# Keeping the tensor engine busy with filler matmuls, moving small weight loads to the sync queue, and reordering scalar and vector prologue work

A Trainium2 kernel in raw Bass, reviewed for correctness before it was run.

## The reference

~~~python
import numpy as np
import jax
import jax.numpy as jnp
def _softmax(x, axis=-1):
    return jax.nn.softmax(x, axis=axis)
def _gelu(x):
    return jax.nn.gelu(x, approximate=True)
def _silu(x):
    return jax.nn.silu(x)
def _sigmoid(x):
    return jax.nn.sigmoid(x)
def _layernorm(x, axis=-1, eps=1e-05):
    m = jnp.mean(x, axis=axis, keepdims=True)
    v = jnp.var(x, axis=axis, keepdims=True)
    return (x - m) / jnp.sqrt(v + eps)
def _scatter_add(tgt, idx, src, axis=0):
    return tgt.at[idx].add(src)
def _segment_sum(src, seg, n):
    return jax.ops.segment_sum(src, seg, n)
kernel_name = 'mk_conv_preact_d1_conv_nchw128_r4_500d5d'
def setup_inputs(seed: int=0):
    np.random.seed(seed)
    _w = jnp.asarray
    def _rec_inputs():
        import jax
        import jax.numpy as jnp
        _gk = jax.random.key(seed)
        x = 7.22e-05 + 1 * jax.random.normal(jax.random.fold_in(_gk, 1), (16, 32, 16, 16), jnp.float32)
        return x
    x = _rec_inputs()
    def _L0_conv_setup():
        import jax, jax.numpy as jnp
        import numpy as np
        from jax import lax
        K = 4
        OUT_PLANES = 32
        TEMPERATURE = 30.0
        key = jax.random.key(seed)
        ks = jax.random.split(key, 5)
        in_planes, k = (32, 3)
        he_std = float(np.sqrt(2.0)) * (in_planes * k * k) ** (-0.5)
        return {'x': jax.random.normal(ks[0], (16, in_planes, 16, 16), jnp.float32), 'weight': jax.random.normal(ks[1], (K * OUT_PLANES, in_planes, k, k), jnp.float32) * he_std, 'bias': jax.random.normal(ks[2], (K * OUT_PLANES,), jnp.float32) * 0.01, 'se_w1': jax.random.normal(ks[3], (33, in_planes), jnp.float32) * (2.0 / 33) ** 0.5, 'se_w2': jax.random.normal(ks[4], (K, 33), jnp.float32) * (2.0 / K) ** 0.5, 'se_b2': jnp.zeros((K,), jnp.float32)}
    _L0_conv_all = _L0_conv_setup()
    _L0_conv_in = {k: v for k, v in _L0_conv_all.items() if k in ('weight', 'bias', 'se_w1', 'se_w2', 'se_b2')}
    del _L0_conv_all
    return {'x': x, 'L0_conv_weight': _L0_conv_in['weight'], 'L0_conv_bias': _L0_conv_in['bias'], 'L0_conv_se_w1': _L0_conv_in['se_w1'], 'L0_conv_se_w2': _L0_conv_in['se_w2'], 'L0_conv_se_b2': _L0_conv_in['se_b2']}
def reference(x, L0_conv_weight, L0_conv_bias, L0_conv_se_w1, L0_conv_se_w2, L0_conv_se_b2):
    import jax
    import jax.numpy as jnp
    def _L0_conv_ref(x, weight, bias, se_w1, se_w2, se_b2):
        import jax, jax.numpy as jnp
        import numpy as np
        from jax import lax
        K = 4
        OUT_PLANES = 32
        TEMPERATURE = 30.0
        B = x.shape[0]
        pooled = x.mean(axis=(2, 3))
        h = jax.nn.relu(pooled @ se_w1.T)
        logits = h @ se_w2.T + se_b2
        attn = jax.nn.softmax(logits / TEMPERATURE, axis=1)
        y = lax.conv_general_dilated(x, weight, window_strides=(1, 1), padding=[(1, 1), (1, 1)], dimension_numbers=('NCHW', 'OIHW', 'NCHW'))
        y = y + bias[None, :, None, None]
        Ho, Wo = (y.shape[2], y.shape[3])
        y = y.reshape(B, K, OUT_PLANES, Ho, Wo)
        return jnp.einsum('bk,bkohw->bohw', attn, y)
    def _gn(v, G=32, eps=1e-05):
        B_, C_, H_, W_ = v.shape
        g = v.reshape(B_, G, C_ // G, H_, W_)
        m = jnp.mean(g, axis=(2, 3, 4), keepdims=True)
        s = jnp.var(g, axis=(2, 3, 4), keepdims=True)
        return ((g - m) / jnp.sqrt(s + eps)).reshape(v.shape)
    def _ln_c(v, eps=1e-06):
        m = jnp.mean(v, axis=1, keepdims=True)
        s = jnp.var(v, axis=1, keepdims=True)
        return (v - m) / jnp.sqrt(s + eps)
    def _ln_t(v, eps=1e-05):
        m = jnp.mean(v, axis=-1, keepdims=True)
        s = jnp.var(v, axis=-1, keepdims=True)
        return (v - m) / jnp.sqrt(s + eps)
    def _to_tokens(v):
        B_, C_, H_, W_ = v.shape
        return v.reshape(B_, C_, H_ * W_).transpose(0, 2, 1)
    def _from_tokens(t, like):
        B_, C_, H_, W_ = like.shape
        return t.transpose(0, 2, 1).reshape(B_, C_, H_, W_)
    x = x + _L0_conv_ref(_gn(x), L0_conv_weight, L0_conv_bias, L0_conv_se_w1, L0_conv_se_w2, L0_conv_se_b2)
    return x
_drawn_inputs = setup_inputs
def setup_inputs(seed=0):
    import zlib
    import numpy as np
    out = dict(_drawn_inputs(seed))
    spreads = {'L0_conv_se_b2': (0.0, 0.8)}
    factors = {'L0_conv_bias': 8.0}
    for name, (base, spread) in spreads.items():
        noise = np.random.default_rng([zlib.crc32(name.encode()), seed]).standard_normal(out[name].shape)
        drawn = base * np.exp(spread * noise) if base else spread * noise
        out[name] = jnp.asarray(drawn.astype(out[name].dtype))
    for name, factor in factors.items():
        out[name] = (out[name] * factor).astype(out[name].dtype)
    return out
~~~

## The kernel before

This version passed the check below.

~~~python
from contextlib import ExitStack
import concourse.bass as bass
from concourse import mybir
F32 = mybir.dt.float32
ALU = mybir.AluOpType
ACT = mybir.ActivationFunctionType
AX_X = mybir.AxisListType.X
GN_EPS = 1e-5
TEMPERATURE = 30.0
def repeat(ap, axis, n):
    longer = ap.unsqueeze(axis)
    shape = list(longer.shape)
    shape[axis] = n
    return longer.broadcast_to(shape)
def preact_dynamic_conv(nc: bass.Bass, x, weight, bias, se_w1, se_w2, se_b2, out):
    B, C, H, W = x.shape
    KO, _, KH, KW = weight.shape
    HID = se_w1.shape[0]
    K = se_w2.shape[0]
    O = KO // K
    PIX = H * W
    P = 128
    QUADS = P // C
    ROUNDS = B // QUADS
    STACK = KH * C
    PADW = W + 2
    HALVES = 2
    BH = B // HALVES
    assert C == 32 and O == 32 and KO == P and KH == 3 and KW == 3 and P % C == 0 and HID < 63
    x_nat_dram = x.rearrange("(g j) c h w -> (j c) g (h w)", g=ROUNDS)
    out_dram = out.rearrange("(g j) c h w -> (j c) g (h w)", g=ROUNDS)
    x_chan_dram = x.rearrange("b c h w -> c b (h w)")
    w_dram = weight.rearrange("n c kh kw -> n (c kh kw)")
    ctx = ExitStack()
    with ctx:
        def sb(name, shape):
            return ctx.enter_context(nc.sbuf_tensor(name, shape, F32))
        def pb(name, shape):
            return ctx.enter_context(nc.psum_tensor(name, shape, F32))
        def sem(name):
            return ctx.enter_context(nc.semaphore(name))
        x_nat = sb("x_nat", [P, ROUNDS, PIX])
        x_raw = sb("x_raw", [STACK, B, PIX])
        x_pad = sb("x_pad", [P, B, H, PADW])
        y_sb = sb("y_sb", [P, ROUNDS, PIX])
        w_raw = sb("w_raw", [P, C * KH * KW])
        bias_col = sb("bias_col", [P, 1])
        w1_rep = sb("w1_rep", [HID, QUADS, C])
        w2_ext = sb("w2_ext", [K, HID + 1])
        ident = sb("ident", [P, P])
        diag_c = sb("diag_c", [P, C])
        in_quad = sb("in_quad", [P, QUADS])
        pick_chan = sb("pick_chan", [P, STACK])
        expert_rows = sb("expert_rows", [K, P])
        ones = sb("ones", [HID + 1, P])
        minus_half = sb("minus_half", [P, ROUNDS])
        w_stack = sb("w_stack", [P, KW, P])
        w1_t = sb("w1_t", [P, HID])
        w2_t = sb("w2_t", [HID + 1, P])
        bn_raw = sb("bn_raw", [P, ROUNDS, 6])
        x_sum = sb("x_sum", [P, ROUNDS])
        MEAN, RSTD, NBIAS = range(3)
        stat = sb("stat", [P, 3, ROUNDS])
        resid_mean = sb("resid_mean", [P, ROUNDS])
        mean_by_quad = sb("mean_by_quad", [P, ROUNDS, QUADS])
        pooled_by_quad = sb("pooled_by_quad", [P, ROUNDS, QUADS])
        stat_by_quad = sb("stat_by_quad", [P, 3, ROUNDS, QUADS])
        stat_rep = sb("stat_rep", [STACK, 3, B])
        hidden = sb("hidden", [HID + 1, B])
        hidden_w2 = sb("hidden_w2", [HID + 1, K, B])
        top = sb("top", [P, B])
        below_top = sb("below_top", [P, K + 1, B])
        e_all = sb("e_all", [P, K + 1, B])
        e_sum = sb("e_sum", [P, B])
        e_rsum = sb("e_rsum", [P, ROUNDS, QUADS])
        e_rsum_quad = sb("e_rsum_quad", [P, ROUNDS, QUADS])
        out_scale = sb("out_scale", [P, ROUNDS])
        attn_diag = sb("attn_diag", [P, B, O])
        mixed = sb("mixed", [P, KW, B, O])
        mix_ps = pb("mix_ps", [P, KW, 512])
        conv_ps = pb("conv_ps", [P, ROUNDS, 512])
        logit_ps = pb("logit_ps", [P, 512])
        w1t_ps = conv_ps[:, 0, 0:HID]
        hidden_ps = conv_ps[0:HID, 0, 64:64 + B]
        w2t_ps = conv_ps[0:HID + 1, 1, 0:P]
        stat_ps = conv_ps[0:STACK, 2, 0:3 * B]
        logits = logit_ps[:, 0:(K + 1) * B]
        nat_in = [sem(f"nat_in{h}") for h in range(HALVES)]
        raw_in = [sem(f"raw_in{h}") for h in range(HALVES)]
        w1_in = sem("w1_in")
        w2_in = sem("w2_in")
        w_in = sem("w_in")
        bias_in = sem("bias_in")
        ident_zero = sem("ident_zero")
        ident_ready = sem("ident_ready")
        raw_edge_ready = sem("raw_edge_ready")
        pool_consts = sem("pool_consts")
        pad_ready = sem("pad_ready")
        w_stack_zero = sem("w_stack_zero")
        w_stack_ready = sem("w_stack_ready")
        masks_ready = sem("masks_ready")
        w1t_done = sem("w1t_done")
        w1t_ready = sem("w1t_ready")
        w2t_done = sem("w2t_done")
        w2t_ready = sem("w2t_ready")
        sums_ready = sem("sums_ready")
        bn_ready = sem("bn_ready")
        aggr_ready = sem("aggr_ready")
        vareps_ready = sem("vareps_ready")
        rstd_ready = sem("rstd_ready")
        chain = sem("chain")
        pooled_ready = sem("pooled_ready")
        stat_ready = sem("stat_ready")
        hidden_done = sem("hidden_done")
        stat_done = sem("stat_done")
        stat_rep_ready = sem("stat_rep_ready")
        hidden_ready = sem("hidden_ready")
        hidden_w2_ready = sem("hidden_w2_ready")
        hidden_w2_preset = sem("hidden_w2_preset")
        logits_done = sem("logits_done")
        below_top_ready = sem("below_top_ready")
        e_ready = sem("e_ready")
        diag_ready = sem("diag_ready")
        mix_done = sem("mix_done")
        mixed_by_act = sem("mixed_by_act")
        mixed_by_dve = sem("mixed_by_dve")
        norm_by_act = sem("norm_by_act")
        norm_by_dve = sem("norm_by_dve")
        edge_zero = sem("edge_zero")
        conv_done = sem("conv_done")
        y_ready = sem("y_ready")
        y_out = sem("y_out")
        def quad_of(r):
            return slice(QUADS * r, QUADS * (r + 1))
        def half_of(r):
            return r // (ROUNDS // HALVES)
        def load_raw(eng, half):
            bs = slice(BH * half, BH * (half + 1))
            for dy in range(KH):
                lo, hi = max(0, 1 - dy) * W, (H - max(0, dy - 1)) * W
                move = (dy - 1) * W
                eng.dma_start(x_raw[dy * C:(dy + 1) * C, bs, lo:hi],
                              x_chan_dram[:, bs, lo + move:hi + move]).then_inc(raw_in[half], 16)
        def evacuated_by_act(piece):
            return piece % KW != 1
        ACT_NORM = (0, 2)
        DVE_NORM = (1, 3)
        def mix_cols(piece):
            half, dx = divmod(piece, KW)
            return dx, slice(BH * half, BH * (half + 1)), slice(BH * O * half, BH * O * (half + 1))
        block = ctx.enter_context(nc.Block())
        @block.sync
        def _(sp):
            for half in range(HALVES):
                gs = slice(ROUNDS // HALVES * half, ROUNDS // HALVES * (half + 1))
                sp.dma_start(x_nat[:, gs, :], x_nat_dram[:, gs, :]).then_inc(nat_in[half], 16)
            sp.dma_start(w_raw[:], w_dram).then_inc(w_in, 16)
            for half in range(HALVES):
                load_raw(sp, half)
            for r in range(ROUNDS):
                sp.wait_ge(y_ready, r + 1)
                sp.dma_start(out_dram[:, r, :], y_sb[:, r, :]).then_inc(y_out, 16)
            sp.wait_ge(y_out, 16 * ROUNDS)
        @block.gpsimd
        def _(pool):
            pool.dma_start(w1_rep[:], repeat(se_w1, 1, QUADS)).then_inc(w1_in, 16)
            nc.gpsimd.memset(ident[:], 0.0).then_inc(ident_zero, 1)
            pool.wait_ge(ident_zero, 1)
            nc.gpsimd.affine_select(out=ident[:], in_=ident[:], compare_op=ALU.not_equal, fill=1.0, base=0,
                                    pattern=[[-1, P]], channel_multiplier=1).then_inc(ident_ready, 1)
            pool.dma_start(w2_ext[:, 0:HID], se_w2).then_inc(w2_in, 16)
            pool.dma_start(w2_ext[:, HID:HID + 1], se_b2.rearrange("(k a) -> k a", a=1)).then_inc(w2_in, 16)
            pool.dma_start(bias_col[:], bias.rearrange("(n a) -> n a", a=1)).then_inc(bias_in, 16)
            nc.gpsimd.memset(ones[:], 1.0).then_inc(pool_consts, 1)
            nc.gpsimd.memset(hidden[:], 1.0).then_inc(pool_consts, 1)
            nc.gpsimd.memset(minus_half[:], -0.5).then_inc(pool_consts, 1)
            nc.gpsimd.memset(w_stack[:, :, STACK:P], 0.0).then_inc(w_stack_zero, 1)
            nc.gpsimd.memset(x_pad[0:STACK, :, :, 0:PADW:PADW - 1], 0.0).then_inc(pad_ready, 1)
            pool.wait_ge(pad_ready, 1)
            nc.gpsimd.memset(x_pad[STACK:P, 0:BH, :, :], 1.0).then_inc(pad_ready, 1)
            pool.wait_ge(pad_ready, 2)
            pool.wait_ge(vareps_ready, 1)
            nc.gpsimd.tensor_tensor(stat[:, RSTD, :], stat[:, RSTD, :], minus_half[:], ALU.pow
                                    ).then_inc(rstd_ready, 1)
            pool.wait_ge(w_in, 16)
            nc.gpsimd.tensor_copy(w_stack[:, :, 0:STACK].rearrange("p dx (dy c) -> p dx dy c", dy=KH),
                                  w_raw[:].rearrange("p (c dy dx) -> p dx dy c", dy=KH, dx=KW)
                                  ).then_inc(w_stack_ready, 1)
            pool.wait_ge(bias_in, 16)
            pool.wait_ge(w_stack_zero, 1)
            nc.gpsimd.tensor_copy(w_stack[:, 1, STACK:STACK + 1], bias_col[:]).then_inc(w_stack_ready, 1)
            pool.wait_ge(w_stack_ready, 2)
            nc.gpsimd.memset(x_pad[STACK:P, BH:B, :, :], 1.0).then_inc(pad_ready, 1)
            pool.wait_ge(pad_ready, 3)
            for r in range(ROUNDS):
                pool.wait_ge(norm_by_act, len(ACT_NORM) * (r + 1))
                pool.wait_ge(norm_by_dve, len(DVE_NORM) * (r + 1))
                if r:
                    pool.wait_ge(edge_zero, 2 * r)
                nc.gpsimd.memset(x_pad[0:C, quad_of(r), 0, 1:W + 1], 0.0).then_inc(edge_zero, 1)
                pool.wait_ge(edge_zero, 2 * r + 1)
                nc.gpsimd.memset(x_pad[2 * C:3 * C, quad_of(r), H - 1, 1:W + 1], 0.0).then_inc(edge_zero, 1)
        @block.scalar
        def _(act):
            nc.scalar.preload_act_table(ACT.Exp)
            act.wait_ge(w1t_done, 1)
            nc.scalar.activation(w1_t[:], w1t_ps, ACT.Copy).then_inc(w1t_ready, 1)
            act.wait_ge(w2t_done, 1)
            nc.scalar.activation(w2_t[:], w2t_ps, ACT.Copy).then_inc(w2t_ready, 1)
            for g in range(ROUNDS):
                act.wait_ge(nat_in[half_of(g)], 16)
                nc.scalar.activation(y_sb[:, g, :], x_nat[:, g, :], ACT.Copy, accum_out=x_sum[:, g:g + 1]
                                     ).then_inc(sums_ready, 1)
            def normalise(r):
                act.wait_ge(raw_in[half_of(r)], 16 * KH)
                for q in ACT_NORM:
                    b = QUADS * r + q
                    nc.scalar.activation(x_pad[0:STACK, b, :, 1:W + 1],
                                         x_raw[:, b, :].rearrange("p (h w) -> p h w", h=H), ACT.Identity,
                                         scale=stat_rep[:, RSTD, b:b + 1], bias=stat_rep[:, NBIAS, b:b + 1]
                                         ).then_inc(norm_by_act, 1)
            def evacuate(piece):
                dx, bs, cols = mix_cols(piece)
                act.wait_ge(mix_done, piece + 1)
                nc.scalar.activation(mixed[:, dx, bs, :], mix_ps[:, dx, cols], ACT.Copy).then_inc(mixed_by_act, 1)
            act.wait_ge(stat_done, 1)
            nc.scalar.activation(stat_rep[:], stat_ps, ACT.Copy).then_inc(stat_rep_ready, 1)
            act.wait_ge(stat_rep_ready, 1)
            act.wait_ge(raw_edge_ready, 2)
            act.wait_ge(below_top_ready, 1)
            nc.scalar.activation(e_all[:], below_top[:], ACT.Exp, scale=1.0 / TEMPERATURE).then_inc(e_ready, 1)
            normalise(0)
            normalise(1)
            for piece in (0, 2):
                evacuate(piece)
            normalise(2)
            for piece in (3, 5):
                evacuate(piece)
            normalise(3)
        @block.vector
        def _(dve):
            nc.vector.memset(x_raw[0:C, :, 0:W], 0.0).then_inc(raw_edge_ready, 1)
            nc.vector.memset(x_raw[2 * C:3 * C, :, PIX - W:PIX], 0.0).then_inc(raw_edge_ready, 1)
            dve.wait_ge(ident_ready, 1)
            nc.vector.tensor_reduce(diag_c[:], ident[:].rearrange("p (j c) -> p c j", c=C), AX_X, ALU.add
                                    ).then_inc(masks_ready, 1)
            nc.vector.tensor_reduce(in_quad[:], ident[:].rearrange("p (j c) -> p j c", c=C), AX_X, ALU.add
                                    ).then_inc(masks_ready, 1)
            nc.vector.tensor_copy(expert_rows[:].rearrange("k (e o) -> k e o", e=K),
                                  repeat(ident[0:K, 0:K], 2, O)).then_inc(masks_ready, 1)
            dve.wait_ge(masks_ready, 1)
            nc.vector.tensor_copy(pick_chan[:].rearrange("p (d c) -> p d c", d=KH),
                                  repeat(diag_c[:], 1, KH)).then_inc(masks_ready, 1)
            dve.wait_ge(w2t_ready, 1)
            nc.vector.tensor_copy(hidden_w2[:], w2_t[:].rearrange("h (k o) -> h k o", k=K)[:, :, 0:B]
                                  ).then_inc(hidden_w2_preset, 1)
            for g in range(ROUNDS):
                dve.wait_ge(nat_in[half_of(g)], 16)
                nc.vector.bn_stats(bn_raw[:, g, :], x_nat[:, g, :]).then_inc(bn_ready, 1)
            for g in range(ROUNDS):
                dve.wait_ge(bn_ready, g + 1)
                nc.vector.bn_aggr(stat[:, MEAN:RSTD + 1, g], bn_raw[:, g, :]).then_inc(aggr_ready, 1)
            dve.wait_ge(aggr_ready, ROUNDS)
            nc.vector.tensor_scalar(stat[:, RSTD, :], stat[:, RSTD, :], GN_EPS, None, ALU.add
                                    ).then_inc(vareps_ready, 1)
            dve.wait_ge(sums_ready, ROUNDS)
            nc.vector.scalar_tensor_tensor(out=resid_mean[:], in0=x_sum[:], scalar=1.0 / PIX,
                                           in1=stat[:, MEAN, :], op0=ALU.mult, op1=ALU.subtract
                                           ).then_inc(chain, 1)
            dve.wait_ge(masks_ready, 4)
            dve.wait_ge(chain, 1)
            nc.vector.tensor_tensor(mean_by_quad[:], repeat(resid_mean[:], 2, QUADS), repeat(in_quad[:], 1, ROUNDS),
                                    ALU.mult).then_inc(chain, 1)
            dve.wait_ge(rstd_ready, 1)
            dve.wait_ge(chain, 2)
            nc.vector.tensor_tensor(pooled_by_quad[:], mean_by_quad[:], repeat(stat[:, RSTD, :], 2, QUADS), ALU.mult
                                    ).then_inc(pooled_ready, 1)
            nc.vector.scalar_tensor_tensor(out=stat[:, NBIAS, :], in0=stat[:, MEAN, :], scalar=-1.0,
                                           in1=stat[:, RSTD, :], op0=ALU.mult, op1=ALU.mult).then_inc(chain, 1)
            dve.wait_ge(chain, 3)
            nc.vector.tensor_tensor(stat_by_quad[:].rearrange("p s g j -> p (s g) j"),
                                    repeat(stat[:].rearrange("p s g -> p (s g)"), 2, QUADS),
                                    repeat(in_quad[:], 1, 3 * ROUNDS), ALU.mult).then_inc(stat_ready, 1)
            dve.wait_ge(pool_consts, 3)
            dve.wait_ge(hidden_w2_preset, 1)
            dve.wait_ge(hidden_done, 1)
            nc.vector.scalar_tensor_tensor(out=hidden_w2[0:HID], in0=repeat(hidden_ps, 1, K), scalar=0.0,
                                           in1=w2_t[0:HID].rearrange("h (k o) -> h k o", k=K)[:, :, 0:B],
                                           op0=ALU.max, op1=ALU.mult).then_inc(hidden_w2_ready, 1)
            nc.vector.tensor_scalar(hidden[0:HID, :], hidden_ps, 0.0, None, ALU.max).then_inc(hidden_ready, 1)
            dve.wait_ge(logits_done, 1)
            nc.vector.tensor_reduce(top[:], logit_ps[:, 0:K * B].rearrange("p (k b) -> p b k", k=K), AX_X, ALU.max
                                    ).then_inc(chain, 1)
            dve.wait_ge(chain, 4)
            nc.vector.tensor_tensor(below_top[:], logits.rearrange("p (k b) -> p k b", b=B),
                                    repeat(top[:], 1, K + 1), ALU.subtract
                                    ).then_inc(below_top_ready, 1)
            def normalise(r):
                dve.wait_ge(raw_in[half_of(r)], 16 * KH)
                for q in DVE_NORM:
                    b = QUADS * r + q
                    nc.vector.tensor_scalar(x_pad[0:STACK, b, :, 1:W + 1],
                                            x_raw[:, b, :].rearrange("p (h w) -> p h w", h=H),
                                            stat_rep[:, MEAN, b:b + 1], stat_rep[:, RSTD, b:b + 1],
                                            ALU.subtract, ALU.mult).then_inc(norm_by_dve, 1)
            def evacuate(piece):
                dx, bs, cols = mix_cols(piece)
                dve.wait_ge(mix_done, piece + 1)
                nc.vector.tensor_copy(mixed[:, dx, bs, :], mix_ps[:, dx, cols].rearrange("p (b o) -> p b o", o=O)
                                      ).then_inc(mixed_by_dve, 1)
            dve.wait_ge(stat_rep_ready, 1)
            dve.wait_ge(raw_edge_ready, 2)
            dve.wait_ge(e_ready, 1)
            for half in range(HALVES):
                bs = slice(BH * half, BH * (half + 1))
                nc.vector.tensor_tensor(attn_diag[:, bs, :], repeat(e_all[:, K, bs], 2, O),
                                        repeat(diag_c[:], 1, BH), ALU.mult).then_inc(diag_ready, 1)
            normalise(0)
            normalise(1)
            evacuate(1)
            normalise(2)
            evacuate(4)
            normalise(3)
            nc.vector.tensor_reduce(e_sum[:], e_all[:, 0:K, :].rearrange("p k b -> p b k"), AX_X, ALU.add
                                    ).then_inc(chain, 1)
            dve.wait_ge(chain, 5)
            nc.vector.reciprocal(e_rsum[:].rearrange("p g j -> p (g j)"), e_sum[:]).then_inc(chain, 1)
            dve.wait_ge(chain, 6)
            nc.vector.tensor_tensor(e_rsum_quad[:], e_rsum[:], repeat(in_quad[:], 1, ROUNDS), ALU.mult
                                    ).then_inc(chain, 1)
            dve.wait_ge(chain, 7)
            nc.vector.tensor_reduce(out_scale[:], e_rsum_quad[:], AX_X, ALU.add).then_inc(chain, 1)
            dve.wait_ge(chain, 8)
            for r in range(ROUNDS):
                dve.wait_ge(conv_done, r + 1)
                nc.vector.scalar_tensor_tensor(out=y_sb[:, r, :], in0=conv_ps[:, r, 0:PIX],
                                               scalar=out_scale[:, r:r + 1], in1=x_nat[:, r, :],
                                               op0=ALU.mult, op1=ALU.add).then_inc(y_ready, 1)
        @block.tensor
        def _(pe):
            pe.wait_ge(ident_ready, 1)
            pe.wait_ge(w1_in, 16)
            nc.tensor.matmul(w1t_ps, w1_rep[:].rearrange("n j c -> n (j c)"), ident[0:HID, 0:HID],
                             start=True, stop=True).then_inc(w1t_done, 1)
            pe.wait_ge(w2_in, 32)
            pe.wait_ge(masks_ready, 3)
            nc.tensor.matmul(w2t_ps, w2_ext[:], expert_rows[:], start=True, stop=True).then_inc(w2t_done, 1)
            pe.wait_ge(w1t_ready, 1)
            pe.wait_ge(pooled_ready, 1)
            nc.tensor.matmul(hidden_ps, w1_t[:], pooled_by_quad[:].rearrange("p g j -> p (g j)"),
                             start=True, stop=True).then_inc(hidden_done, 1)
            pe.wait_ge(masks_ready, 4)
            pe.wait_ge(stat_ready, 1)
            nc.tensor.matmul(stat_ps, pick_chan[:], stat_by_quad[:].rearrange(
                "p s g j -> p (s g j)"), start=True, stop=True).then_inc(stat_done, 1)
            pe.wait_ge(hidden_w2_ready, 1)
            nc.tensor.matmul(logit_ps[:, 0:K * B], ones[:], hidden_w2[:].rearrange("h k b -> h (k b)"),
                             start=True, stop=True)
            pe.wait_ge(w2t_ready, 1)
            pe.wait_ge(hidden_ready, 1)
            nc.tensor.matmul(logit_ps[:, K * B:(K + 1) * B], w2_t[:], hidden[:], start=True, stop=True
                             ).then_inc(logits_done, 1)
            pe.wait_ge(w_stack_ready, 2)
            for piece in range(HALVES * KW):
                dx, bs, cols = mix_cols(piece)
                if dx == 0:
                    pe.wait_ge(diag_ready, piece // KW + 1)
                if piece >= KW:
                    if evacuated_by_act(piece - KW):
                        pe.wait_ge(mixed_by_act, 1 + (piece - KW) // 2)
                    else:
                        pe.wait_ge(mixed_by_dve, 1)
                nc.tensor.matmul(mix_ps[:, dx, cols], w_stack[:, dx, :], attn_diag[:, bs, :].rearrange(
                    "p b o -> p (b o)"), start=True, stop=True).then_inc(mix_done, 1)
            pe.wait_ge(pad_ready, 3)
            for r in range(ROUNDS):
                half = half_of(r)
                pe.wait_ge(edge_zero, 2 * (r + 1))
                pe.wait_ge(mixed_by_act, 2 * (half + 1))
                pe.wait_ge(mixed_by_dve, half + 1)
                for dx in range(KW):
                    for q in range(QUADS):
                        b = QUADS * r + q
                        last = nc.tensor.matmul(conv_ps[q * O:(q + 1) * O, r, 0:PIX], mixed[:, dx, b, :],
                                                x_pad[:, b, :, dx:dx + W], start=(dx == 0), stop=(dx == KW - 1))
                last.then_inc(conv_done, 1)
_INS = ["x", "L0_conv_weight", "L0_conv_bias", "L0_conv_se_w1", "L0_conv_se_w2", "L0_conv_se_b2"]
def kernel(**inputs):
    import numpy as np
    import concourse.bacc as bacc
    from concourse.bass_utils import run_bass_kernel_spmd
    nc = bacc.Bacc("TRN2", target_bir_lowering=False, num_devices=1)
    arrays, args = {}, []
    for name in _INS:
        a = np.ascontiguousarray(inputs[name])
        arrays[f"in_{name}"] = a
        args.append(nc.dram_tensor(f"in_{name}", a.shape, mybir.dt.from_np(a.dtype), kind="ExternalInput").ap())
    result = nc.dram_tensor("out_0", arrays["in_x"].shape, F32, kind="ExternalOutput").ap()
    preact_dynamic_conv(nc, *args, result)
    ran = run_bass_kernel_spmd(nc, [arrays], core_ids=[0])
    return ran.results[0]["out_0"]
~~~

## The change

The change shortens the prologue of the pre-activation dynamic convolution. Bf16 filler matmuls on a view of the identity run in the gaps between the small prologue matmuls, so that the tensor engine's clock is already up when the mixing and convolution matmuls start. The small weight and bias loads move from the GpSimd queue to the sync queue. The scalar engine takes its channel sums before it evacuates the transposed gate weights, and the vector engine presets `hidden_w2` later, so that neither engine stalls early on those weights.

~~~diff
--- before.py
+++ after.py
@@ -6,8 +6,9 @@
 ACT = mybir.ActivationFunctionType
 AX_X = mybir.AxisListType.X
 GN_EPS = 1e-5
 TEMPERATURE = 30.0
+WARM = (4, 20, 1, 8)
 def repeat(ap, axis, n):
     longer = ap.unsqueeze(axis)
     shape = list(longer.shape)
     shape[axis] = n
@@ -79,8 +80,9 @@
         mixed = sb("mixed", [P, KW, B, O])
         mix_ps = pb("mix_ps", [P, KW, 512])
         conv_ps = pb("conv_ps", [P, ROUNDS, 512])
         logit_ps = pb("logit_ps", [P, 512])
+        filler = ident[:].bitcast(mybir.dt.bfloat16)
         w1t_ps = conv_ps[:, 0, 0:HID]
         hidden_ps = conv_ps[0:HID, 0, 64:64 + B]
         w2t_ps = conv_ps[0:HID + 1, 1, 0:P]
         stat_ps = conv_ps[0:STACK, 2, 0:3 * B]
@@ -153,25 +155,25 @@
         def _(sp):
             for half in range(HALVES):
                 gs = slice(ROUNDS // HALVES * half, ROUNDS // HALVES * (half + 1))
                 sp.dma_start(x_nat[:, gs, :], x_nat_dram[:, gs, :]).then_inc(nat_in[half], 16)
+            sp.dma_start(w1_rep[:], repeat(se_w1, 1, QUADS)).then_inc(w1_in, 16)
+            sp.dma_start(w2_ext[:, 0:HID], se_w2).then_inc(w2_in, 16)
+            sp.dma_start(w2_ext[:, HID:HID + 1], se_b2.rearrange("(k a) -> k a", a=1)).then_inc(w2_in, 16)
             sp.dma_start(w_raw[:], w_dram).then_inc(w_in, 16)
+            sp.dma_start(bias_col[:], bias.rearrange("(n a) -> n a", a=1)).then_inc(bias_in, 16)
             for half in range(HALVES):
                 load_raw(sp, half)
             for r in range(ROUNDS):
                 sp.wait_ge(y_ready, r + 1)
                 sp.dma_start(out_dram[:, r, :], y_sb[:, r, :]).then_inc(y_out, 16)
             sp.wait_ge(y_out, 16 * ROUNDS)
         @block.gpsimd
         def _(pool):
-            pool.dma_start(w1_rep[:], repeat(se_w1, 1, QUADS)).then_inc(w1_in, 16)
             nc.gpsimd.memset(ident[:], 0.0).then_inc(ident_zero, 1)
             pool.wait_ge(ident_zero, 1)
             nc.gpsimd.affine_select(out=ident[:], in_=ident[:], compare_op=ALU.not_equal, fill=1.0, base=0,
                                     pattern=[[-1, P]], channel_multiplier=1).then_inc(ident_ready, 1)
-            pool.dma_start(w2_ext[:, 0:HID], se_w2).then_inc(w2_in, 16)
-            pool.dma_start(w2_ext[:, HID:HID + 1], se_b2.rearrange("(k a) -> k a", a=1)).then_inc(w2_in, 16)
-            pool.dma_start(bias_col[:], bias.rearrange("(n a) -> n a", a=1)).then_inc(bias_in, 16)
             nc.gpsimd.memset(ones[:], 1.0).then_inc(pool_consts, 1)
             nc.gpsimd.memset(hidden[:], 1.0).then_inc(pool_consts, 1)
             nc.gpsimd.memset(minus_half[:], -0.5).then_inc(pool_consts, 1)
             nc.gpsimd.memset(w_stack[:, :, STACK:P], 0.0).then_inc(w_stack_zero, 1)
@@ -202,16 +204,16 @@
                 nc.gpsimd.memset(x_pad[2 * C:3 * C, quad_of(r), H - 1, 1:W + 1], 0.0).then_inc(edge_zero, 1)
         @block.scalar
         def _(act):
             nc.scalar.preload_act_table(ACT.Exp)
+            for g in range(ROUNDS):
+                act.wait_ge(nat_in[half_of(g)], 16)
+                nc.scalar.activation(y_sb[:, g, :], x_nat[:, g, :], ACT.Copy, accum_out=x_sum[:, g:g + 1]
+                                     ).then_inc(sums_ready, 1)
             act.wait_ge(w1t_done, 1)
             nc.scalar.activation(w1_t[:], w1t_ps, ACT.Copy).then_inc(w1t_ready, 1)
             act.wait_ge(w2t_done, 1)
             nc.scalar.activation(w2_t[:], w2t_ps, ACT.Copy).then_inc(w2t_ready, 1)
-            for g in range(ROUNDS):
-                act.wait_ge(nat_in[half_of(g)], 16)
-                nc.scalar.activation(y_sb[:, g, :], x_nat[:, g, :], ACT.Copy, accum_out=x_sum[:, g:g + 1]
-                                     ).then_inc(sums_ready, 1)
             def normalise(r):
                 act.wait_ge(raw_in[half_of(r)], 16 * KH)
                 for q in ACT_NORM:
                     b = QUADS * r + q
@@ -250,11 +252,8 @@
                                   repeat(ident[0:K, 0:K], 2, O)).then_inc(masks_ready, 1)
             dve.wait_ge(masks_ready, 1)
             nc.vector.tensor_copy(pick_chan[:].rearrange("p (d c) -> p d c", d=KH),
                                   repeat(diag_c[:], 1, KH)).then_inc(masks_ready, 1)
-            dve.wait_ge(w2t_ready, 1)
-            nc.vector.tensor_copy(hidden_w2[:], w2_t[:].rearrange("h (k o) -> h k o", k=K)[:, :, 0:B]
-                                  ).then_inc(hidden_w2_preset, 1)
             for g in range(ROUNDS):
                 dve.wait_ge(nat_in[half_of(g)], 16)
                 nc.vector.bn_stats(bn_raw[:, g, :], x_nat[:, g, :]).then_inc(bn_ready, 1)
             for g in range(ROUNDS):
@@ -270,8 +269,11 @@
             dve.wait_ge(masks_ready, 4)
             dve.wait_ge(chain, 1)
             nc.vector.tensor_tensor(mean_by_quad[:], repeat(resid_mean[:], 2, QUADS), repeat(in_quad[:], 1, ROUNDS),
                                     ALU.mult).then_inc(chain, 1)
+            dve.wait_ge(w2t_ready, 1)
+            nc.vector.tensor_copy(hidden_w2[:], w2_t[:].rearrange("h (k o) -> h k o", k=K)[:, :, 0:B]
+                                  ).then_inc(hidden_w2_preset, 1)
             dve.wait_ge(rstd_ready, 1)
             dve.wait_ge(chain, 2)
             nc.vector.tensor_tensor(pooled_by_quad[:], mean_by_quad[:], repeat(stat[:, RSTD, :], 2, QUADS), ALU.mult
                                     ).then_inc(pooled_ready, 1)
@@ -337,30 +339,37 @@
                                                scalar=out_scale[:, r:r + 1], in1=x_nat[:, r, :],
                                                op0=ALU.mult, op1=ALU.add).then_inc(y_ready, 1)
         @block.tensor
         def _(pe):
+            def keep_warm(n):
+                for _ in range(n):
+                    nc.tensor.matmul(mix_ps[:, KW - 1, 0:2 * P], filler[:, 0:P], filler, start=True, stop=True)
             pe.wait_ge(ident_ready, 1)
+            keep_warm(WARM[0])
             pe.wait_ge(w1_in, 16)
             nc.tensor.matmul(w1t_ps, w1_rep[:].rearrange("n j c -> n (j c)"), ident[0:HID, 0:HID],
                              start=True, stop=True).then_inc(w1t_done, 1)
             pe.wait_ge(w2_in, 32)
             pe.wait_ge(masks_ready, 3)
             nc.tensor.matmul(w2t_ps, w2_ext[:], expert_rows[:], start=True, stop=True).then_inc(w2t_done, 1)
+            keep_warm(WARM[1])
             pe.wait_ge(w1t_ready, 1)
             pe.wait_ge(pooled_ready, 1)
             nc.tensor.matmul(hidden_ps, w1_t[:], pooled_by_quad[:].rearrange("p g j -> p (g j)"),
                              start=True, stop=True).then_inc(hidden_done, 1)
             pe.wait_ge(masks_ready, 4)
             pe.wait_ge(stat_ready, 1)
             nc.tensor.matmul(stat_ps, pick_chan[:], stat_by_quad[:].rearrange(
                 "p s g j -> p (s g j)"), start=True, stop=True).then_inc(stat_done, 1)
+            keep_warm(WARM[2])
             pe.wait_ge(hidden_w2_ready, 1)
             nc.tensor.matmul(logit_ps[:, 0:K * B], ones[:], hidden_w2[:].rearrange("h k b -> h (k b)"),
                              start=True, stop=True)
             pe.wait_ge(w2t_ready, 1)
             pe.wait_ge(hidden_ready, 1)
             nc.tensor.matmul(logit_ps[:, K * B:(K + 1) * B], w2_t[:], hidden[:], start=True, stop=True
                              ).then_inc(logits_done, 1)
+            keep_warm(WARM[3])
             pe.wait_ge(w_stack_ready, 2)
             for piece in range(HALVES * KW):
                 dx, bs, cols = mix_cols(piece)
                 if dx == 0:
~~~

## The check

The check is the build for the chip, then a run in the instruction-level simulator with its race detector on. The run must end, and the outputs must be finite and agree with the reference within bounds. The ways it can end:

A. it passes
B. a data race: two accesses to the same memory (SBUF, PSUM or DRAM) that nothing orders, a PSUM bank conflict among them
C. a semaphore race: a wait that different increments can meet, or an increment or clear that is not ordered with a wait and can change what the wait sees
D. deadlock or hang: instructions wait on each other for ever, whether the build finds the cycle, the simulator stops, or the run times out
E. NaN or inf turns up in an output or on the way
F. wrong values: finite, but they differ from the reference by more than the check allows
G. a read of memory that was never written or still holds another tile's data, or an access out of bounds
H. the build refuses the kernel: no space, an operand or instruction that the hardware rules do not allow, or a check of the builder such as low-precision accumulation
I. the chip stops the program with an error

## The review, before the run

**Filler matmuls and their bank.** `keep_warm` writes `mix_ps[:, KW - 1, 0:2 * P]`, which is columns 0:256 of the third mix bank. The real users of those bytes are piece 2 (dx 2, half 0, columns 0:256) and its evacuation. All 33 fillers (4+20+1+8) precede the piece loop in PE program order.

ACT reads the bank only after `act.wait_ge(mix_done, piece + 1)`, that is `mix_done >= 3`. Piece 2 overwrites all 256 columns with `start=True`. Piece 5 uses columns 256:512 and also starts fresh.

The fillers carry no semaphore, so the argument rests on PE completing matmuls in order, as the Trainium skill's TensorE page states. The earlier version already relied on that: the first logit matmul has no increment, and the `conv_ps` accumulations have none between them.

No other engine touches this bank while fillers run. `mix_ps` takes 3 banks, `conv_ps` 4 and `logit_ps` 1, exactly 8. ACT's reads of `w1t_ps`, `w2t_ps` and `stat_ps`, and DVE's reads of `hidden_ps` and the logits, are in the other five banks.

**Filler operands.** `ident` is 128 by 128 fp32, so its bf16 view is 128 by 256. The stationary slice is 128 columns, and the moving operand and output are both 256 columns, under the 512 limit. The first filler follows `pe.wait_ge(ident_ready, 1)`, and `ident` is never written again. Each fp32 word is 0 or 0x3F800000, so its halves are bf16 0.0 and 1.0, with no NaN pattern. Accumulation is in fp32 PSUM. The least certain point is whether `bitcast` on an access pattern widens the last dimension. If it kept 128 columns, the build would refuse the shape.

**Moved DMAs.** `w1_rep`, both parts of `w2_ext` and `bias_col` keep their semaphores, and each DMA is issued once. The waits are `w1_in` 16, `w2_in` 32 and `bias_in` 16. The two `w2_in` transfers share a semaphore, but the wait asks for the full total, so a partial mix cannot satisfy it. None casts or accumulates, so the sync queue may issue them. The zero-stride repeat is on the source side only. The sync queue waits on nothing before these loads.

**GpSimd after the removal.** Its remaining sequence is unchanged. `ident_zero` still orders the memset before `affine_select`. `bias_in` and `w_stack_zero` still guard the bias column of `w_stack`. No removed DMA ordered a later GpSimd access.

**Scalar order.** The four sum activations now wait only on `nat_in`, which depends on DMAs alone. Then come `w1t_done` and `w2t_done`. `y_sb` is still scratch here, and the later DVE write to it follows `dve.wait_ge(sums_ready, ROUNDS)`. The later evacuation of `w1t_ps` is safe because `hidden_ps`, in the same bank, is written after `pe.wait_ge(w1t_ready, 1)`. `w2t_ps` is read before `w2t_ready`, which PE waits on before the second logit matmul, well before conv round 1 reuses that bank.

**Vector order and deadlock.** DVE now waits on `w2t_ready` after `mean_by_quad`. That needs ACT past the sums and PE past `w2t_ps`. PE needs `w2_in` and `masks_ready >= 3`, which DVE issues before any of this. PE waits for `pooled_ready` only after issuing the w2 transpose and 20 fillers, so there is no cycle. `hidden_w2_preset` is still waited on before the overwrite of `hidden_w2`. Row `HID` of `hidden_w2` still comes from the preset, so the logit matmul reads no unwritten row.

**Chain counts.** The moved copy increments `hidden_w2_preset`, not `chain`. The values stay 1 (`resid_mean`), 2 (`mean_by_quad`), 3 (`NBIAS`), 4 (`top`) and 5 to 8 at the tail. `masks_ready` still reaches 4.

**Numerics.** No operand or formula feeding an output changed. Both moved blocks compute the same values from the same inputs.

The place that deserves the least trust is the `filler` view and its unsignalled repeated writes.

A 89%, B 3%, C 1%, D 1%, E 0.5%, F 1%, G 0.5%, H 3.5%, I 0.5%

Forecast: A

## The result

The version passed the check.

## Which parts matter

Each of these was run through the same check:

- the change without its part at lines 157 to 166 (from `sp.dma_start(w_raw[:], w_dram).then_inc(w_in, 16)`) of the kernel before: deadlocked ("DeadlockException: Deadlock detected! / simulate(): machine quiescent with 8 timeline(s) still parked — deadlock: /   core 0 I-133: parked on SemWait { wait: SyncWait { sync_type: semaphore, id: 118, ant_name: Some("w2t_done"), wait_mode: sem_ge_imm, wait_value: Some(1), wait_reg: None }, receive_overhead_ns: 8 }")
- the change without its part at lines 171 to 206 (from `pool.dma_start(w2_ext[:, 0:HID], se_w2).then_inc(w2_in, 16)`) of the kernel before: failed with a data race ("RaceCondition: Single-core race (core 0) / WRITE(w2_ext) without proper synchronization with prior op WRITE(w2_ext) that updates w2_in to 16, but this WRITE only waited on w2_in >= 0. Both are SDMA packets (numbered per (queue, engine) ring, over the whole run, in the order their producers registered them): prior is packets on SWDGE queue 0 (qPoolDynamic) engines 0,1,2,3 (#0 on engine 0); current is packets on HWDGE queue of SP (qSPDynamicHW) engines 0,1,2,3 (#3 on engine 0): different DMA queues, and nothing but a waited semaphore orders packets across ")
- the change without its part at lines 210 to 256 (from `for g in range(ROUNDS):`) of the kernel before: failed with a data race ("RaceCondition: Single-core race (core 0) / WRITE(y_sb) without proper synchronization with prior op WRITE(y_sb) which is Activation instruction #1, but this WRITE is only synchronized with Activation instructions through #0. / Prior Instruction I-126 : ACT Activation wait:S[nat_in0]>=16 out=[dt.float32@y_sb_set:[[1024, 128], [1, 256]], dt.float32@x_sum_set:[[4, 128], [1, 1]]] in=[dt.float32@x_nat_set:[[1024, 128], [1, 256]], 0, 1, 0] func=ActivationFunctionType.Copy  update:S[sums_ready]++1")

## Why

The change passes because each moved piece keeps exactly one producer and its full semaphore total, and because the filler writes stay in a bank that nobody else uses until PE has moved on.

**Moved loads.** `w1_rep`, both parts of `w2_ext` and `bias_col` are each issued once, now from the sync queue. `pe.wait_ge(w2_in, 32)` asks for the sum of two transfers, so neither transfer alone can release it. Two runs show both ways of halving this move.

- In the run without lines 157 to 166, the old GpSimd load of `w1_rep` returns. The loads of `w2_ext` and `bias_col` then exist nowhere. In PE order, `pe.wait_ge(w2_in, 32)` stands before the matmul into `w2t_ps` that increments `w2t_done`. ACT comes to `act.wait_ge(w2t_done, 1)` after the `w1_t` copy. PE can never pass its wait, so ACT waits for it for ever; the report names ACT's side, `w2t_done`.
- In the run without lines 171 to 206, both queues load `w2_ext`. The detector reported `WRITE(w2_ext)` against `WRITE(w2_ext)`, with "different DMA queues" between them. The value 32 could then also have been met by other transfers than the intended two.

**Scalar reorder.** The sums write `y_sb` as scratch, and DVE's real write follows `dve.wait_ge(sums_ready, ROUNDS)`. In the run without lines 210 to 256, the old loop stays beside the new one, so ACT writes each slice of `y_sb` twice, and no wait between the two is on the first write's `sums_ready`. That is the reported race on `WRITE(y_sb)`. Program order on ACT did not count as ordering there.

**Vector reorder.** `dve.wait_ge(w2t_ready, 1)` now follows `mean_by_quad`. It needs ACT past the sums and PE past `w2t_ps`. Before that point PE needs only `ident_ready`, the loads and `masks_ready` at 3, and DVE has produced the mask increments earlier. PE reaches `pe.wait_ge(pooled_ready, 1)` only after issuing the matmul into `w2t_ps`. The copy increments `hidden_w2_preset`, so the `chain` values keep their meaning.

**Fillers.** All 33 write `mix_ps[:, KW - 1, 0:2 * P]` before the piece loop. Piece 2 rewrites those 256 columns with `start=True`, and ACT reads them only after `mix_done` reaches 3. Fillers rewrite the same bytes with no semaphore, which passed. This fits PE completing matmuls in program order, as the Trainium skill's TensorE page says.

The choice of bank matters. The 20 fillers after `w2t_done` can run while ACT reads `w2t_ps`, and the eight after `logits_done` can run while DVE reads `logit_ps`. Aimed at those banks, they would touch a bank under read (not run).

**Not settled.** Nothing shows what the fillers gain. The run without lines 171 to 206 also lacks the new sums loop, and the run without lines 210 to 256 also keeps a second early `hidden_w2` preset. Each stopped at the first fault reported.

## On a chip

A simulator pass does not show that the fillers warm the PE clock: the Trainium skill's TensorE page describes a free-running activity window of about 3.4 µs, so the effect depends on its phase at kernel start and on how long the gaps last. The unsignalled filler writes rest on that page's statement that matmuls complete in program order; no chip run is shown.

## The review in hindsight

The forecast was right. The deciding step was placing the fillers by bank and by program order: "All 33 fillers (4+20+1+8) precede the piece loop in PE program order", together with the `mix_done >= 3` wait and the count of eight banks with disjoint readers. The review also rested the missing semaphores on a property of PE alone rather than on program order in general. The run with the doubled `y_sb` writes bears this out, since two ACT writes in program order were reported as a race.

The checks that each load is "issued once" and that `w2_in` is awaited at its full total match the two runs that broke the DMA move. For the scalar loop, the review checked the later DVE write to `y_sb` but did not say that the old loop had gone. The diff shows its removal, so nothing was lost by that. The build went through, which on the review's own reasoning answers the doubt about `bitcast` widening the last dimension.

## What to carry to other kernels

When a load or a loop moves between queues or within an engine's program, check that the old copy is gone and the new one present: here the missing copy gave a deadlock and the doubled copy a data race. Check each moved wait against the program order of every engine it depends on, and, where the moved instruction increments a semaphore that is awaited at set values, check that each of those values still stands for the same finished instructions. For filler work on PE, choose a PSUM bank that no other engine reads or writes while the fillers run and that holds no unread result or open accumulation group, and see that the first real matmul there overwrites with `start=True`.
